# Macaron block: top-1 expert layer, causal attention, expert layer again

A Trainium2 kernel in raw Bass, and a series of changes to it. Each change is traced through the code, then its result is given.

The kernel runs `STAGES = (0, ATTN, 2)` over `x` held in SBUF: a top-1 mixture-of-experts layer, causal attention, and the same expert layer again. In an expert stage the Vector engine normalises each batch and chooses an expert and a slot row per token, and GpSimd scatters the rows into `slots` by indirect DMA. The sync queue then loads blocks of 128 slots for the expert matmuls, and GpSimd scatters the scaled results into `y_tok`. Attention walks over groups of four heads, with scores on the tensor engine, exponentials on the scalar engine and maxima on Vector. Engines are ordered only by semaphores that count upwards, many of them by batch, group or block, and `take_waits` puts a one-element add into the scratch row `taken` between some waits and the work behind them.

## The inputs

The reference program's inputs, by name, type and shape:

~~~text
L0_attn_x: float32 [8, 512, 128]
L0_attn_w_qkv: float32 [3, 16, 8, 128]
L0_attn_w_o: float32 [128, 128]
L0_ffn_W1: float32 [8, 128, 512]
L0_ffn_b1: float32 [8, 512]
L0_ffn_W2: float32 [8, 512, 128]
L0_ffn_b2: float32 [8, 128]
L0_ffn_Wr: float32 [128, 8]
L0_ffn_br: float32 [8]
~~~

## The kernel

This version passes the check below. Parts that the changes do not touch are left out, as marked.

~~~python
import concourse.bass as bass
from concourse import mybir
from contextlib import ExitStack
FP32 = mybir.dt.float32
BF16 = mybir.dt.bfloat16
I32 = mybir.dt.int32
ACT = mybir.ActivationFunctionType
ALU = mybir.AluOpType
X_AXIS = mybir.AxisListType.X
P = 128
def macaron_kernel(nc, x_in, w_qkv, w_o, W1, b1, W2, b2, Wr, br, out):
    BATCH, S, D = x_in.shape
    T = BATCH * S
    SC = S // P
    NT = T // P
    E, _, F = W1.shape
    FC = F // P
    NB = NT + E
    REGION = T + P
    SLOTS = E * REGION + E * P
    ROW, COL_ID, COL_GATE = D + 2, D, D + 1
    NO_TOKEN = 1 << 20
    EPS = 1e-5
    HEADS, DK = w_qkv.shape[1], w_qkv.shape[2]
    HG = 4
    NG = HEADS // HG
    GROUPS = BATCH * NG
    QP, KP = (0, 0, 0, 1, 1, 2), (0, 1, 2, 0, 1, 0)
    STACK = len(QP) * DK
    MAX_ROW = 96
    MASKED = -1e37
    QSCALE = float(DK) ** -0.5
    CONSTS = 11
    ATTN_CONSTS = 6
    ctx = ExitStack()
    with ctx:
        def sb(name, shape, dt=FP32):
            return ctx.enter_context(nc.sbuf_tensor(name, shape, dt))
        def sem(name):
            return ctx.enter_context(nc.semaphore(name))
        def sems(name, n=3):
            return [sem(f"{name}{i}") for i in range(n)]
        def ffn_sems(name):
            return {L: sem(f"{name}{L}") for L in (0, 2)}
        psum = ctx.enter_context(nc.psum_tensor("psum", [P, 8, 512], FP32))
# ... lines 46 to 60 left out
        before = sb("before", [P, P], BF16)
        ones_sq = sb("ones_sq", [P, P], BF16)
        rank_e = sb("rank_e", [P, E])
        region_e = sb("region_e", [P, E])
        iota_b = sb("iota_b", [P, NB])
        ones8 = sb("ones8", [P, E])
        taken = sb("taken", [1, 7 * BATCH + 2 * NB])
        minus_half = sb("minus_half", [P, SC])
        token_id = sb("token_id", [P, NT], I32)
        no_slot = sb("no_slot", [P, ROW])
        stats = sb("stats", [P, 2, SC, 6])
        mean_var = sb("mean_var", [P, 2, SC, 2])
        var = sb("var", [P, 2, SC])
# ... lines 74 to 126 left out
        slots = nc.dram_tensor("slots", [SLOTS, ROW], FP32, kind="Internal").ap()
        y_tok = [nc.dram_tensor(f"y_tok{L}", [T, D], FP32, kind="Internal").ap() for L in range(2)]
        y_tok = {0: y_tok[0], 2: y_tok[1]}
        stacks = nc.dram_tensor("stacks", [2, BATCH, HEADS, len(QP), DK, S], BF16, kind="Internal").ap()
# ... lines 131 to 213 left out
        TR, LG, RK = 0, 2, 4
        XT, HB, YB = 0, 2, 4
        MISC, ACC, ST, SM = 0, 1, 2, 4
        SM_UNITS = [[(0, 3, 0, 0), (1, 3, 1, 0)], [(2, 3, 0, 0), (3, 3, 1, 0)],
                    [(0, 2, 0, 0), (0, 0, 0, 3 * P), (1, 2, 1, 0), (1, 0, 1, 3 * P)],
                    [(2, 2, 0, 0), (2, 0, 0, 3 * P), (3, 2, 1, 0), (3, 0, 1, 3 * P)],
                    [(0, 1, 0, 0), (1, 1, 0, 2 * P), (2, 1, 1, 0), (3, 1, 1, 2 * P)]]
        ST_UNITS = [[(h, 0, 0)] for h in range(HG)] + [[(h, 1, 0), (h, 3, 3 * P)] for h in range(HG)] + \
                   [[(0, 2, 0), (1, 2, 2 * P)], [(2, 2, 0), (3, 2, 2 * P)]]
        def wait_past(eng, semaphore, value):
            if not isinstance(value, int) or value > 0:
                eng.wait_ge(semaphore, value)
        def take_waits(engine, i):
            engine.tensor_tensor(taken[:, bass.ds(i, 1)], ones8[0:1, 0:1], ones8[0:1, 0:1], ALU.add)
        def blocks_before(L):
            return NB if L == 2 and 0 in STAGES else 0
        def by_batch(eng, step):
            for q in range(2):
                step(q, q, q == 0, False)
            with eng.Fori(1, BATCH // 2 - 1) as j:
                for k in range(2):
                    step(j * 2 + k, k, False, False)
            for q in range(BATCH - 2, BATCH):
                step(q, q % 2, False, q == BATCH - 1)
# ... lines 238 to 247 left out
        def sp_blocks(sp, L):
            N0 = blocks_before(L)
            sp.wait_ge(tables_ready[L], 3)
            with sp.Fori(0, E) as e:
                row = sp.value_load(next_int[0:1, bass.ds(e, 1)], min_val=0, max_val=E * REGION - P)
                sp.dma_start(slots[bass.ds(row, P), :], no_slot[:]).then_inc(padded[L], 16)
            sp.wait_ge(padded[L], 16 * E)
            sp.wait_ge(spare_written, 16)
            for k in range(2 if L == 0 else 1):
                sp.wait_ge(scattered[L][k], 16 * SC * BATCH // (2 if L == 0 else 1))
            def load(b, k):
                row = sp.value_load(blk_row[0:1, bass.ds(b, 1)], min_val=0, max_val=SLOTS - P)
                sp.dma_start(xin[:, k, :], slots[bass.ds(row, P), :]).then_inc(xin_loaded[k], 16)
            for b in range(4):
                load(b, b)
            with sp.Fori(0, NB // 4 - 1) as j:
                for k in range(4):
                    b = j * 4 + k
                    sp.wait_ge(meta_ready, N0 + b + 1)
                    sp.wait_ge(x_transposed, N0 + b + 1)
                    load(b + 4, k)
        def sp_outputs(sp, L):
            for k in range(4):
                sp.wait_ge(y_sent[k], 4 * (blocks_before(L) + NB))
            def step(q, k, first, last):
                wait_past(sp, y_added[L], q - 1)
                sp.dma_start(y_in[:, k], y_tok[L][bass.ds(q * S, S), :].rearrange("(c p) d -> p c d", p=P)
                             ).then_inc(y_loaded[L][k], 16)
            by_batch(sp, step)
        def sp_attention(sp):
            def store_parts(b, k):
                sp.wait_ge(part2_ready, 2 * b + 2)
                for side, which in ((0, QP), (1, KP)):
                    for i, part in enumerate(which):
                        sp.dma_start(stacks[side, bass.ds(b, 1), :, i].rearrange("a h k s -> (a h) k s"),
                                     parts[:, k, side, part, :]).then_inc(parts_stored[k], 16)
            def step(q, k, first, last):
                if not (last or isinstance(q, int) and q == BATCH - 2):
                    sp.wait_ge(y_added[0], q + 1)
                    load_y(q + 2, k)
                store_parts(q, k)
            def load_y(q, k):
                sp.dma_start(y_in[:, k], y_tok[0][bass.ds(q * S, S), :].rearrange("(c p) d -> p c d", p=P)
                             ).then_inc(y_loaded[0][k], 16)
            if 0 in STAGES:
                for k in range(4):
                    sp.wait_ge(y_sent[k], 4 * NB)
                load_y(0, 0)
                load_y(1, 1)
                by_batch(sp, step)
            else:
                by_batch(sp, lambda q, k, first, last: store_parts(q, k))
            for k in range(2):
                sp.wait_ge(parts_stored[k], 16 * 2 * len(QP) * (BATCH // 2))
            def load_stack(b, k):
                for side, dst in ((0, q_stack), (1, k_stack)):
                    src = stacks[side, bass.ds(b, 1), k * HG:(k + 1) * HG]
                    sp.dma_start(dst[0:STACK, k], src.rearrange("a h i k s -> (i k) (a h) s")
                                 ).then_inc(stack_loaded[k], 16)
            def load_shift(k, G):
                sp.wait_ge(max_split, G + 1)
                for part in range(3):
                    sp.dma_start(q_stack[MAX_ROW + part:MAX_ROW + part + 1, k].rearrange("r h (c s) -> r (h c) s", c=SC),
                                 max_part[:, k, part, :]).then_inc(shift_loaded[k], 16)
            sp.wait_ge(stacks_zeroed, 3)
            for k in range(3):
                load_stack(0, k)
            load_shift(0, 0)
            def group(b, k, first, last):
                G = b * NG + k
                if not (last and k > 0):
                    wait_past(sp, st_ready, 10 * G)
                    load_stack(b if k == 0 else b + 1, (k + 3) % NG)
                if not (last and k == NG - 1):
                    load_shift((k + 1) % NG, G + 1)
            by_group(sp, group)
        @block.sync
        def _(sp):
            for q in range(BATCH):
                sp.dma_start(x[:, q * SC:(q + 1) * SC, :], x_in[q].rearrange("(c p) d -> p c d", p=P)
                             ).then_inc(x_loaded[min(q, 2)], 16)
                if q == 0:
                    sp.dma_start(wr[:], Wr).then_inc(router_loaded, 16)
                    sp.dma_start(br_all[:], br.partition_broadcast(P)).then_inc(router_loaded, 16)
                    sp.dma_start(b1_nat[:], b1.rearrange("e (c p) -> (e c) p", p=P)).then_inc(bias_loaded, 16)
                    sp.dma_start(b2_nat[:], b2).then_inc(bias_loaded, 16)
            sp.dma_start(wqkv_nat[:], w_qkv.rearrange("q h k m -> (h k) q m")).then_inc(attn_w_loaded, 16)
            sp.dma_start(wo_nat[:], w_o).then_inc(attn_w_loaded, 16)
            sp.dma_start(w1[:], W1.rearrange("e d f -> d e f")).then_inc(experts_loaded, 16)
            sp.dma_start(w2[:], W2.rearrange("e (c p) d -> p e c d", p=P)).then_inc(experts_loaded, 16)
            sp.wait_ge(consts_ready, CONSTS)
            sp.dma_start(slots[E * REGION:SLOTS, :].rearrange("(c p) d -> p c d", p=P),
                         no_slot[:].unsqueeze(1).to_broadcast([P, E, ROW])).then_inc(spare_written, 16)
            for L in STAGES:
                if L == ATTN:
                    sp_attention(sp)
                    continue
                if L == 0:
                    sp.wait_ge(b2_self, 5)
                    for part in range(3):
                        sp.dma_start(b2_rows[part:part + 1, :], b2_part[:, part, :]).then_inc(b2_placed, 16)
                sp_blocks(sp, L)
            if STAGES[-1] == ATTN:
                sp.wait_ge(proj_added, BATCH)
                sp.dma_start(out.rearrange("a (c p) d -> p (a c) d", p=P), x[:]).then_inc(out_stored, 16)
                sp.wait_ge(out_stored, 16)
            else:
                sp_outputs(sp, STAGES[-1])
                sp.wait_ge(out_stored, 16 * BATCH)
            sp.wait_ge(spare_written, 16)
        def pool_root(pool, L, q, k):
            pool.wait_ge(var_ready[L], q + 1)
            nc.gpsimd.tensor_tensor(root[:, k], var[:, k], minus_half[:], ALU.pow).then_inc(root_ready[L], 1)
        def pool_scatter(pool, L, q, k):
            pool.wait_ge(gate_ready[L], q + 1)
            pool.wait_ge(pos_ready[L], q + 1)
            take_waits(nc.gpsimd, L // 2 * BATCH + q)
            for i in range(SC):
                pool.indirect_dma_start(slots[0:E * REGION, :], bass.IndirectOffsetOnAxis(pos[:, k, i:i + 1], 0),
                                        xh[:, k, i, :], None).then_inc(scattered[L][k], 16)
        def pool_blocks(pool, L):
            N0 = blocks_before(L)
            with pool.Fori(0, NB // 4) as j:
                for k in range(4):
                    b = j * 4 + k
                    pool.wait_ge(y_id_ready, N0 + b + 1)
                    pool.wait_ge(y_copied, N0 + b + 1)
                    take_waits(nc.gpsimd, 5 * BATCH + 2 * BATCH + N0 + b)
                    pool.indirect_dma_start(y_tok[L], bass.IndirectOffsetOnAxis(yb[:, k, D:D + 1].bitcast(I32), 0),
                                            yb[:, k, 0:D], None, bounds_check=T - 1, oob_is_err=False
                                            ).then_inc(y_sent[k], 16)
        def pool_attention(pool):
            def qkv(q, k, first, last):
                if not last:
                    pool_root(pool, ATTN, q + 1, 1 - k)
                for side in range(2):
                    pool.wait_ge(part1_ready, 2 * q + side + 1)
                    nc.gpsimd.tensor_tensor(parts[:, k, side, 2, :], part_rest[:, k, side, :],
                                            parts[:, k, side, 1, :], ALU.subtract).then_inc(part2_ready, 1)
            pool_root(pool, ATTN, 0, 0)
            by_batch(pool, qkv)
            pool.wait_ge(v_copied, BATCH)
            def split_max(k, G):
                def after(n):
                    pool.wait_ge(split_self, 4 * G + n)
                pool.wait_ge(mt_copied, G + 1)
                nc.gpsimd.tensor_tensor(max_part[:, k, 0, :], neg_max[:], zero16[:], ALU.add).then_inc(split_self, 1)
                after(1)
                nc.gpsimd.tensor_tensor(max_rest[:, 0, :], neg_max[:], max_part[:, k, 0, :], ALU.subtract).then_inc(split_self, 1)
                after(2)
                nc.gpsimd.tensor_tensor(max_part[:, k, 1, :], max_rest[:, 0, :], zero16[:], ALU.add).then_inc(split_self, 1)
                after(3)
                nc.gpsimd.tensor_tensor(max_rest[:, 1, :], max_rest[:, 0, :], max_part[:, k, 1, :], ALU.subtract).then_inc(split_self, 1)
                after(4)
                nc.gpsimd.tensor_tensor(max_part[:, k, 2, :], max_rest[:, 1, :], zero16[:], ALU.add).then_inc(max_split, 1)
            def place_v(b, k, parity):
                nc.gpsimd.tensor_copy(v_stat[:, parity, :, :, 0:DK],
                                      vall[:, bass.ds(b * SC, SC), k * HG:(k + 1) * HG, :]).then_inc(v_placed, 1)
            split_max(0, 0)
            place_v(0, 0, 0)
            def group(b, k, first, last):
                G = b * NG + k
# ... lines 410 to 433 left out
            def link(ins):
                count[0] += 1
                ins.then_inc(pool_self, 1)
                pool.wait_ge(pool_self, count[0])
# ... lines 438 to 458 left out
                    def step(q, k, first, last):
                        pool_scatter(pool, 0, q, k)
                        if not (last or isinstance(q, int) and q == BATCH - 2):
                            pool_root(pool, 0, q + 2, k)
# ... lines 463 to 498 left out
        def act_attention(act):
# ... lines 500 to 530 left out
            def exps(G, units):
                for u in units:
                    act.wait_ge(st_ready, 10 * G + u + 1)
                    wait_past(act, pva_done if u < 4 else pvb_done if u < 8 else pvc_done, G)
                    nc.scalar.activation(probs[:, u, :], psum[:, ST + u % 2, :], ACT.Exp).then_inc(exp_done, 1)
            copy_max(0)
            def group(b, k, first, last):
                G = b * NG + k
# ... lines 539 to 559 left out
        def _(act):
            for L in STAGES:
                if L == 0:
                    def step(q, k, first, last):
                        act_exp(act, 0, q, k)
                        if not last:
                            act_tiles(act, 0, q + 1, 1 - k, TR + 1 - k)
# ... lines 567 to 573 left out
            if STAGES[-1] != ATTN:
                def store(q, k, first, last):
                    act.wait_ge(y_added[STAGES[-1]], q + 1)
                    act.dma_start(out[bass.ds(q, 1)].rearrange("a (c p) d -> p (a c) d", p=P),
                                  x[:, bass.ds(q * SC, SC), :]).then_inc(out_stored, 16)
                by_batch(act, store)
        @block.vector
        def _(dve):
            def linker(semaphore, turn, per_turn):
                done = [0]
                def link(ins, wait=True):
                    done[0] += 1
                    assert done[0] <= per_turn
                    ins.then_inc(semaphore, 1)
                    if wait:
                        dve.wait_ge(semaphore, turn * per_turn + done[0])
                return link
            tile_of = lambda ap, t: ap[:, bass.ds(t, 1), :].rearrange("p a d -> p (a d)")
            bc_e = lambda v: v.unsqueeze(2).to_broadcast([P, SC, E])
            bc_t = lambda v: v.unsqueeze(1).to_broadcast([P, SC, E])
            def norm_stats(L, q, k):
                link = linker(stats_self[L], q, 2 * SC)
                for i in range(SC):
                    link(nc.vector.bn_stats(stats[:, k, i, :], tile_of(x, q * SC + i)), wait=(i == SC - 1))
                take_waits(nc.vector, (2 + L) * BATCH + q)
                for i in range(SC):
                    link(nc.vector.bn_aggr(mean_var[:, k, i, :], stats[:, k, i, :]), wait=(i == SC - 1))
                nc.vector.tensor_scalar(var[:, k], mean_var[:, k, :, 1], EPS, None, ALU.add).then_inc(var_ready[L], 1)
            def norm_apply(L, q, k, reader, read):
                link = linker(newton_self[L], q, 4)
                dve.wait_ge(root_ready[L], q + 1)
                link(nc.vector.tensor_tensor(newton[:, k], var[:, k], root[:, k], ALU.mult))
                link(nc.vector.tensor_tensor(newton[:, k], newton[:, k], root[:, k], ALU.mult))
                link(nc.vector.tensor_scalar(newton[:, k], newton[:, k], -0.5, 1.5, ALU.mult, ALU.add))
                link(nc.vector.tensor_tensor(rstd[:, k], root[:, k], newton[:, k], ALU.mult))
                wait_past(dve, reader, read)
                for i in range(SC):
                    nc.vector.tensor_scalar(xh[:, k, i, 0:D], tile_of(x, q * SC + i),
                                            mean_var[:, k, i, 0:1], rstd[:, k, i:i + 1],
                                            ALU.subtract, ALU.mult).then_inc(xh_ready[L], 1)
            def choose(L, q, k, bank):
                link = linker(route_self[L], q, 5)
                dve.wait_ge(logits_ready[L], q + 1)
                lg = psum[:, bank, 0:SC * E].rearrange("p (t e) -> p t e", e=E)
                link(nc.vector.tensor_tensor(logits[:, k], lg, bc_t(br_all[:]), ALU.add))
                link(nc.vector.tensor_reduce(tok[:, k, 0], logits[:, k], X_AXIS, ALU.max))
                nc.vector.tensor_tensor(shifted[:, k], logits[:, k], bc_e(tok[:, k, 0]), ALU.subtract
                                        ).then_inc(shifted_ready[L], 1)
                dve.wait_ge(shifted_ready[L], q + 1)
                link(nc.vector.tensor_scalar(cand[:, k], shifted[:, k], 0.0, None, ALU.is_ge))
                link(nc.vector.tensor_tensor(cand[:, k], cand[:, k], bc_t(rank_e[:]), ALU.mult))
                link(nc.vector.tensor_reduce(tok[:, k, 1], cand[:, k], X_AXIS, ALU.max))
                nc.vector.tensor_tensor(onehot[:, k], bc_t(rank_e[:]), bc_e(tok[:, k, 1]), ALU.is_equal
                                        ).then_inc(onehot_ready[L], 1)
            def place(L, q, k, bank):
                link = linker(pos_self[L], q, 6)
                dve.wait_ge(exp_ready[L], q + 1)
                link(nc.vector.tensor_reduce(tok[:, k, 2], expd[:, k], X_AXIS, ALU.add))
                link(nc.vector.reciprocal(tok[:, k, 3], tok[:, k, 2]))
                nc.vector.tensor_scalar(xh[:, k, :, COL_GATE], tok[:, k, 3], 0.5, None, ALU.mult).then_inc(gate_ready[L], 1)
                link(nc.vector.tensor_copy(xh[:, k, :, COL_ID].bitcast(I32), token_id[:, bass.ds(q * SC, SC)]))
                dve.wait_ge(ranks_ready[L], q + 1)
                ranks = psum[:, bank, 0:SC * E].rearrange("p (t e) -> p t e", e=E)
                link(nc.vector.tensor_tensor(slot[:, k], ranks, bc_t(next_slot[:]), ALU.add))
                link(nc.vector.tensor_tensor(slot[:, k], slot[:, k], onehot[:, k], ALU.mult))
                link(nc.vector.tensor_tensor(next_slot[:], psum[:, bank, SC * E:SC * E + E], next_slot[:], ALU.add))
                with nc.allow_low_precision(reason="whole numbers, exact in int32"):
                    nc.vector.tensor_reduce(pos[:, k], slot[:, k], X_AXIS, ALU.add).then_inc(pos_ready[L], 1)
            def tables(L):
                link = linker(table_self[L], 0, 16)
                blk, end, gap, cnt = (per_e[:, i, :] for i in range(4))
                nc.vector.tensor_copy(next_int[:], next_slot[:]).then_inc(tables_ready[L], 1)
                link(nc.vector.tensor_tensor(cnt, next_slot[:], region_e[:], ALU.subtract))
                link(nc.vector.tensor_scalar(per_e_int[:, 0, :], cnt, float(P - 1), None, ALU.add))
                link(nc.vector.tensor_scalar(per_e_int[:, 1, :], per_e_int[:, 0, :], 7, None, ALU.arith_shift_right))
                link(nc.vector.tensor_copy(blk, per_e_int[:, 1, :]))
                link(nc.vector.tensor_tensor_scan(end, ones8[:], blk, 0.0, ALU.mult, ALU.add))
                link(nc.vector.tensor_scalar(gap, blk, -float(P), float(REGION), ALU.mult, ALU.add))
                link(nc.vector.tensor_tensor(blk_cmp[:], end.unsqueeze(1).to_broadcast([P, NB, E]),
                                             iota_b[:].unsqueeze(2).to_broadcast([P, NB, E]), ALU.is_le))
                link(nc.vector.tensor_reduce(blk_e[:], blk_cmp[:], X_AXIS, ALU.add))
                link(nc.vector.tensor_scalar(blk_e[:], blk_e[:], float(E - 1), None, ALU.min))
                nc.vector.tensor_copy(blk_expert[:], blk_e[:]).then_inc(tables_ready[L], 1)
                link(nc.vector.tensor_tensor(blk_add[:], blk_cmp[:], gap.unsqueeze(1).to_broadcast([P, NB, E]), ALU.mult))
                link(nc.vector.tensor_reduce(blk_at[:], blk_add[:], X_AXIS, ALU.add))
                link(nc.vector.tensor_scalar(blk_e[:], iota_b[:], float(P), None, ALU.mult))
                link(nc.vector.tensor_tensor(blk_at[:], blk_at[:], blk_e[:], ALU.add))
                nc.vector.tensor_copy(blk_row[:], blk_at[:]).then_inc(tables_ready[L], 1)
            def blocks(L):
                N0 = blocks_before(L)
                def stage_w1(b, k, k4):
                    e = dve.value_load(blk_expert[0:1, bass.ds(b, 1)], min_val=0, max_val=E - 1)
                    wait_past(dve, h_ready, N0 + b - 1)
                    nc.vector.tensor_copy(b1_now[:, k4], b1T[:, bass.ds(e, 1), :].rearrange("p a c -> p (a c)")
                                          ).then_inc(b1_staged, 1)
                    nc.vector.tensor_copy(w1_now[:, k, :], w1[:, bass.ds(e, 1), :].rearrange("p a f -> p (a f)")
                                          ).then_inc(w1_staged, 1)
                def copy_xT(b, k, k4):
                    dve.wait_ge(x_transposed, N0 + b + 1)
                    nc.vector.tensor_copy(xT[:, k, :], psum[:, XT + k, 0:P]).then_inc(xT_ready, 1)
                    nc.vector.tensor_copy(meta[:, k4].bitcast(I32), xin[:, k4, COL_ID:COL_GATE + 1].bitcast(I32)
                                          ).then_inc(meta_ready, 1)
                def copy_y(b, k, k4):
                    if not isinstance(b, int) or N0 + b >= 4:
                        dve.wait_ge(y_sent[k4], 4 * N0 + (b - k4) * 4)
                    dve.wait_ge(meta_ready, N0 + b + 1)
                    nc.vector.tensor_copy(yb[:, k4, D:D + 1].bitcast(I32), meta[:, k4, 0:1].bitcast(I32)
                                          ).then_inc(y_id_ready, 1)
                    dve.wait_ge(y_ready, N0 + b + 1)
                    nc.vector.tensor_scalar(yb[:, k4, 0:D], psum[:, YB + k, 0:D], meta[:, k4, 1:2], None, ALU.mult
                                            ).then_inc(y_copied, 1)
                def step(i, m):
                    copy_xT(i + 1, (m + 1) % 2, (m + 1) % 4)
                    stage_w1(i + 2, m % 2, (m + 2) % 4)
                    copy_y(i - 1, (m - 1) % 2, (m - 1) % 4)
# ... lines 689 to 703 left out
            def add_y(L, q, k):
                dve.wait_ge(y_loaded[L][k], turns(q, k, 16))
                xq = x[:, bass.ds(q * SC, SC), :]
                nc.vector.tensor_tensor(xq, y_in[:, k], xq, ALU.add).then_inc(y_added[L], 1)
            def attention():
                def rests(q, k):
                    for side in range(2):
# ... lines 711 to 713 left out
                        nc.vector.scalar_tensor_tensor(part_rest[:, k, side, :], psum[:, 2 + 2 * side + k, :],
                                                       QSCALE if side == 0 else 1.0, parts[:, k, side, 0, :],
                                                       ALU.mult, ALU.subtract).then_inc(rest_ready, 1)
                def arrive(q, k):
                    if 0 in STAGES:
                        add_y(0, q, k)
                        dve.wait_ge(y_added[0], q + 1)
                        take_waits(nc.vector, 5 * BATCH + q)
                    norm_stats(ATTN, q, k)
                def apply(q, k):
                    norm_apply(ATTN, q, k, tiles_transposed[ATTN], q - 1)
                def qkv(q, k, first, last):
                    if not last:
                        apply(q + 1, 1 - k)
# ... lines 728 to 738 left out
                def reduce_unit(G, u, k, parity):
                    dve.wait_ge(sm_ready, 5 * G + u + 1)
                    two = psum[:, SM + 2 * parity:SM + 2 * parity + 2, :]
                    if u < 2:
                        last = nc.vector.tensor_reduce(row_max[:, k, 2 * u:2 * u + 2, 3], two, X_AXIS, ALU.max)
                    elif u < 4:
                        h = 2 * (u - 2)
                        nc.vector.tensor_reduce(row_max[:, k, h:h + 2, 2], two[:, :, 0:3 * P], X_AXIS, ALU.max)
                        last = nc.vector.tensor_reduce(row_max[:, k, h:h + 2, 0], two[:, :, 3 * P:4 * P], X_AXIS, ALU.max)
                    else:
                        last = nc.vector.tensor_reduce(row_max[:, k, :, 1],
                                                       two.rearrange("p a (h t) -> p (a h) t", h=2), X_AXIS, ALU.max)
                    last.then_inc(sm_reduced, 1)
                def normalise(b, k):
                    G = b * NG + k
                    dve.wait_ge(accT_ready, G + 1)
                    heads = psum[:, MISC, :].rearrange("p (c h r) -> p c h r", c=SC, h=HG)
                    nc.vector.reciprocal(recip[:], heads[:, :, :, DK]).then_inc(recip_ready, 1)
                    dve.wait_ge(recip_ready, G + 1)
                    if k == 0:
                        wait_past(dve, catT_ready, b)
                    nc.vector.tensor_tensor(cat[:, :, k * HG * DK:(k + 1) * HG * DK].rearrange("p c (h d) -> p c h d", h=HG),
                                            heads[:, :, :, 0:DK],
                                            recip[:].unsqueeze(3).to_broadcast([P, SC, HG, DK]), ALU.mult
                                            ).then_inc(cat_ready, 1)
                def add_projection(b):
                    dve.wait_ge(proj_ready, b + 1)
                    xb = x[:, bass.ds(b * SC, SC), :].rearrange("p c d -> p (c d)")
                    nc.vector.tensor_tensor(xb, psum[:, MISC, :], xb, ALU.add).then_inc(proj_added, 1)
                def stats2(b):
                    dve.wait_ge(proj_added, b + 1)
                    take_waits(nc.vector, 6 * BATCH + b)
                    norm_stats(2, b, 0)
                def apply2(b):
                    norm_apply(2, b, 0, scattered[2][0], b * (16 * SC))
                def place2(b):
                    place(2, b, 0, MISC)
                if FRONT2:
                    nc.vector.tensor_copy(next_slot[:], region_e[:])
                for G in range(2):
                    for u in range(5):
                        reduce_unit(G, u, G, (5 * G + u) % 2)
                def group(b, k, first, last):
                    G = b * NG + k
                    more = not (last and k >= NG - 2)
                    front = FRONT2 and not first
                    for u in range(5):
                        if more:
                            reduce_unit(G + 2, u, (k + 2) % NG, (5 * k + u) % 2)
                        if front and k == 2 and u == 0:
                            apply2(b - 1)
                        if u == 1 and not (first and k == 0):
                            normalise(b if k else b - 1, (k - 1) % NG)
                        if front and k == 3 and u == 3:
                            place2(b - 1)
                        if front and k == 2 and u == 4:
                            choose(2, b - 1, 0, MISC)
                        if u == 4 and k == 1 and not first:
                            add_projection(b - 1)
                            if front:
                                stats2(b - 1)
                by_group(dve, group)
                normalise(BATCH - 1, NG - 1)
                add_projection(BATCH - 1)
                if FRONT2:
# ... lines 804 to 806 left out
                    place2(BATCH - 1)
                dve.wait_ge(proj_added, BATCH)
            nc.vector.memset(q_stack[:].bitcast(FP32), 0.0).then_inc(stacks_zeroed, 1)
            nc.vector.memset(k_stack[0:MAX_ROW].bitcast(FP32), 0.0).then_inc(stacks_zeroed, 1)
            nc.vector.memset(k_stack[MAX_ROW:P], 1.0).then_inc(stacks_zeroed, 1)
            dve.wait_ge(consts_ready, CONSTS)
            for L in STAGES:
                if L == 0:
                    nc.vector.tensor_copy(next_slot[:], region_e[:])
                    for q in range(2):
                        dve.wait_ge(x_loaded[q], 16)
                        norm_stats(0, q, q)
                        if q == 0:
                            norm_apply(0, 0, 0, None, 0)
                    link = linker(b2_self, 0, 5)
                    dve.wait_ge(bias_loaded, 32)
                    for part in range(3):
                        src = b2_nat if part == 0 else b2_rest
                        link(nc.vector.tensor_copy(b2_part[:, part, :], src[:]))
                        if part < 2:
                            link(nc.vector.tensor_tensor(b2_rest[:], src[:], b2_part[:, part, :], ALU.subtract))
                    dve.wait_ge(x_loaded[2], 16 * (BATCH - 2))
                    dve.wait_ge(router_loaded, 32)
                    def step(q, k, first, last):
                        choose(0, q, k, LG + k)
                        if not last:
                            norm_apply(0, q + 1, 1 - k, scattered[0][1 - k],
                                       0 if isinstance(q, int) and q < 1 else turns(q + 1, 1 - k, 16 * SC) - 16 * SC)
                        place(0, q, k, RK + k)
                        if not (last or isinstance(q, int) and q == BATCH - 2):
                            norm_stats(0, q + 2, k)
                    by_batch(dve, step)
                    tables(0)
                    dve.wait_ge(b1_transposed, 1)
                    nc.vector.tensor_copy(b1T[:], psum[:, 6, 0:E * FC].rearrange("p (e c) -> p e c", c=FC)).then_inc(b1_ready, 1)
                    dve.wait_ge(b1_ready, 1)
                    dve.wait_ge(tables_ready[0], 3)
                    dve.wait_ge(experts_loaded, 32)
                    blocks(0)
                elif L == ATTN:
# ... lines 847 to 850 left out
                else:
                    tables(L)
                    dve.wait_ge(tables_ready[L], 3)
                    blocks(L)
            if STAGES[-1] != ATTN:
# ... lines 856 to 879 left out
        def pe_blocks(pe, L):
            N0 = blocks_before(L)
            def x_transpose(b, k, k4, turn):
                pe.wait_ge(xin_loaded[k4], 4 * N0 + (turn + 1) * 16)
                nc.tensor.transpose(psum[:, XT + k, 0:P], xin[:, k4, 0:D], ident[:]).then_inc(x_transposed, 1)
            def layer1(b, k):
                pe.wait_ge(w1_staged, N0 + b + 1)
                pe.wait_ge(xT_ready, N0 + b + 1)
                for c in range(FC):
                    last = nc.tensor.matmul(psum[:, HB + k, c * P:(c + 1) * P], w1_now[:, k, c * P:(c + 1) * P],
                                            xT[:, k, :], start=True, stop=True)
                last.then_inc(h_ready, 1)
            def layer2(b, k):
                e = pe.value_load(blk_expert[0:1, bass.ds(b, 1)], min_val=0, max_val=E - 1)
                if not isinstance(b, int) or N0 + b >= 2:
                    pe.wait_ge(y_copied, N0 + b - 1)
                nc.tensor.matmul(psum[:, YB + k, 0:D], ones3[:], b2_rows[:, bass.ds(e * D, D)],
                                 start=True, stop=False)
# ... lines 898 to 903 left out
            def step(i, m, turn):
                layer1(i, m % 2)
                x_transpose(i + 1, (m + 1) % 2, (m + 1) % 4, turn)
                layer2(i - 1, (m - 1) % 2)
# ... lines 908 to 922 left out
        def pe_attention(pe):
# ... lines 924 to 951 left out
            def scores_by_query(G, u, k, parity):
                if u == 0:
                    pe.wait_ge(stack_loaded[k], arrived(G, k, 32))
                wait_past(pe, sm_reduced, 5 * G + u - 1)
                for h, c, bank, col in SM_UNITS[u]:
                    n = (c + 1) * P
                    o = psum[:, SM + 2 * parity + bank, col:col + n]
                    nc.tensor.matmul(o, q_stack[0:MAX_ROW, k, h, c * P:n], k_stack[0:MAX_ROW, k, h, 0:n],
                                     start=True, stop=False)
                    last = nc.tensor.matmul(o[:, n - P:n], ident_b[:], mask_q[:], start=False, stop=True)
                last.then_inc(sm_ready, 1)
            def transpose_max(G, k):
                pe.wait_ge(sm_reduced, 5 * G + 5)
                nc.tensor.transpose(psum[0:HG * SC, MISC, 0:P], row_max[:, k].rearrange("p h c -> p (h c)"),
                                    ident[:]).then_inc(mt_ready, 1)
            def scores_by_key(G, k, units):
                for u in units:
                    if u == 0:
                        pe.wait_ge(shift_loaded[k], arrived(G, k, 48))
                    wait_past(pe, exp_done, 10 * G + u - 1)
                    for h, j, col in ST_UNITS[u]:
                        n = S - j * P
                        o = psum[:, ST + u % 2, col:col + n]
                        nc.tensor.matmul(o, k_stack[:, k, h, j * P:(j + 1) * P], q_stack[:, k, h, j * P:S],
                                         start=True, stop=False)
                        last = nc.tensor.matmul(o[:, 0:P], ident_b[:], mask_k[:], start=False, stop=True)
                    last.then_inc(st_ready, 1)
# ... lines 979 to 987 left out
            def weigh_a(G, parity):
                wait_past(pe, acc_copied, G)
                pe.wait_ge(v_placed, G + 1)
                weigh_v(G, parity, [(0, lambda h: h, lambda h: 0)], 4, pva_done)
# ... lines 992 to 995 left out
            def transpose_acc(G):
                pe.wait_ge(acc_copied, G + 1)
                for c in range(SC):
                    last = nc.tensor.transpose(psum[:, MISC, c * P:(c + 1) * P], acc[:, c * P:(c + 1) * P], ident[:])
                last.then_inc(accT_ready, 1)
# ... lines 1001 to 1004 left out
            def project(b):
                pe.wait_ge(catT_copied, b + 1)
                for c in range(SC):
                    last = nc.tensor.matmul(psum[:, MISC, c * P:(c + 1) * P], catT[:, c * P:(c + 1) * P], woT[:],
# ... lines 1009 to 1014 left out
            def group(b, k, first, last):
                G = b * NG + k
                old = not (first and k == 0)
                more = not (last and k >= NG - 2)
                front = FRONT2 and not first
                def by_query(u):
                    if more:
                        scores_by_query(G + 2, u, (k + 2) % NG, (5 * k + u) % 2)
                if first and k == 0:
                    pe.wait_ge(mt_copied, 1)
                elif k == 1 and not first:
                    pe.wait_ge(catT_copied, b)
                elif k == 2 and not first:
                    pe.wait_ge(proj_added, b)
                elif k == 3 and front:
                    pe.wait_ge(shifted_ready[2], b)
                else:
                    wait_past(pe, cat_ready, G - 1)
                    if k == 0 and front:
                        wait_past(pe, pos_ready[2], b - 1)
                if not (last and k == NG - 1):
                    transpose_max(G + 1, (k + 1) % NG)
                scores_by_key(G, k, (0, 1))
                if old:
                    weigh_c(G - 1, (k - 1) % 2)
                by_query(0)
                scores_by_key(G, k, (2, 3))
                by_query(1)
                if old:
                    wait_past(pe, mt_copied, GROUPS if last and k == NG - 1 else G + 2)
                    transpose_acc(G - 1)
                scores_by_key(G, k, (4, 5))
                weigh_a(G, k % 2)
                by_query(2)
                if front and k == 2:
                    pe.wait_ge(cat_ready, G)
                    pe_transpose_batch(pe, 2, b - 1, 0, MISC)
                if front and k == 3:
                    pe.wait_ge(cat_ready, G)
                    pe_ranks(pe, 2, b - 1, 0, MISC)
                scores_by_key(G, k, (6, 7))
                by_query(3)
                if not first:
                    if k == 0:
                        pe.wait_ge(cat_ready, G)
                        transpose_cat(b - 1)
                    if k == 1:
                        pe.wait_ge(cat_ready, G)
                        project(b - 1)
                    if front and k == 2:
# ... lines 1065 to 1070 left out
            if FRONT2:
                pe.wait_ge(pos_ready[2], BATCH - 1)
            else:
                pe.wait_ge(cat_ready, GROUPS - 1)
            transpose_acc(GROUPS - 1)
            pe.wait_ge(cat_ready, GROUPS)
            transpose_cat(BATCH - 1)
            project(BATCH - 1)
            if FRONT2:
                pe.wait_ge(proj_added, BATCH)
                pe_transpose_batch(pe, 2, BATCH - 1, 0, MISC)
                pe_router(pe, 2, BATCH - 1, 0, MISC)
                pe.wait_ge(shifted_ready[2], BATCH)
                pe_ranks(pe, 2, BATCH - 1, 0, MISC)
        @block.tensor
        def _(pe):
            pe.wait_ge(consts_ready, CONSTS)
            for L in STAGES:
                if L == 0:
                    pe.wait_ge(bias_loaded, 32)
                    nc.tensor.transpose(psum[:, 6, 0:E * FC], b1_nat[:], ident[0:E * FC, 0:E * FC]).then_inc(b1_transposed, 1)
                    pe_transpose_batch(pe, 0, 0, 0, TR)
                    pe.wait_ge(router_loaded, 32)
                    pe_router(pe, 0, 0, 0, LG)
                    def step(q, k, first, last):
                        if not last:
                            pe_transpose_batch(pe, 0, q + 1, 1 - k, TR + 1 - k)
                        pe_ranks(pe, 0, q, k, RK + k)
                        if not last:
                            pe_router(pe, 0, q + 1, 1 - k, LG + 1 - k)
# ... lines 1101 to 1106 left out
ATTN = 1
STAGES = (0, ATTN, 2)
FRONT2 = True
_INS = ["L0_attn_x", "L0_attn_w_qkv", "L0_attn_w_o", "L0_ffn_W1", "L0_ffn_b1", "L0_ffn_W2", "L0_ffn_b2",
        "L0_ffn_Wr", "L0_ffn_br"]
def kernel(**inputs):
# ... lines 1113 to 1117 left out
    for name in _INS:
        a = np.ascontiguousarray(inputs[name])
        arrays[f"in_{name}"] = a
        args.append(nc.dram_tensor(f"in_{name}", a.shape, mybir.dt.from_np(a.dtype), kind="ExternalInput").ap())
    shape = inputs["L0_attn_x"].shape
    args.append(nc.dram_tensor("out_x", shape, FP32, kind="ExternalOutput").ap())
# ... lines 1124 to 1127 left out
~~~

## The check

Each version is built for the chip and then run in the instruction-level simulator with its race detector on. The run must end, and the outputs must be finite and agree with the reference within bounds. A version can fail by a data race (a PSUM bank conflict among them), a semaphore race, a deadlock, NaN or inf, wrong values, a read of memory that it has not written, or a refusal by the build. The simulator fills memory that was never written with NaN and refuses most reads of bytes that still belong to an earlier tile.

## Change 1, to the kernel above

~~~diff
--- before.py
+++ after.py
@@ -64,7 +64,6 @@
         region_e = sb("region_e", [P, E])
         iota_b = sb("iota_b", [P, NB])
         ones8 = sb("ones8", [P, E])
-        taken = sb("taken", [1, 7 * BATCH + 2 * NB])
         minus_half = sb("minus_half", [P, SC])
         token_id = sb("token_id", [P, NT], I32)
         no_slot = sb("no_slot", [P, ROW])
@@ -223,8 +222,6 @@
         def wait_past(eng, semaphore, value):
             if not isinstance(value, int) or value > 0:
                 eng.wait_ge(semaphore, value)
-        def take_waits(engine, i):
-            engine.tensor_tensor(taken[:, bass.ds(i, 1)], ones8[0:1, 0:1], ones8[0:1, 0:1], ALU.add)
         def blocks_before(L):
             return NB if L == 2 and 0 in STAGES else 0
         def by_batch(eng, step):
@@ -361,8 +358,8 @@
         def pool_scatter(pool, L, q, k):
             pool.wait_ge(gate_ready[L], q + 1)
             pool.wait_ge(pos_ready[L], q + 1)
-            take_waits(nc.gpsimd, L // 2 * BATCH + q)
             for i in range(SC):
+                pool.wait_ge(consts_ready, CONSTS)
                 pool.indirect_dma_start(slots[0:E * REGION, :], bass.IndirectOffsetOnAxis(pos[:, k, i:i + 1], 0),
                                         xh[:, k, i, :], None).then_inc(scattered[L][k], 16)
         def pool_blocks(pool, L):
@@ -370,9 +367,9 @@
             with pool.Fori(0, NB // 4) as j:
                 for k in range(4):
                     b = j * 4 + k
+                    pool.wait_ge(y_copied, N0 + b + 1)
                     pool.wait_ge(y_id_ready, N0 + b + 1)
-                    pool.wait_ge(y_copied, N0 + b + 1)
-                    take_waits(nc.gpsimd, 5 * BATCH + 2 * BATCH + N0 + b)
+                    pool.wait_ge(tables_ready[L], 3)
                     pool.indirect_dma_start(y_tok[L], bass.IndirectOffsetOnAxis(yb[:, k, D:D + 1].bitcast(I32), 0),
                                             yb[:, k, 0:D], None, bounds_check=T - 1, oob_is_err=False
                                             ).then_inc(y_sent[k], 16)
@@ -595,7 +592,6 @@
                 link = linker(stats_self[L], q, 2 * SC)
                 for i in range(SC):
                     link(nc.vector.bn_stats(stats[:, k, i, :], tile_of(x, q * SC + i)), wait=(i == SC - 1))
-                take_waits(nc.vector, (2 + L) * BATCH + q)
                 for i in range(SC):
                     link(nc.vector.bn_aggr(mean_var[:, k, i, :], stats[:, k, i, :]), wait=(i == SC - 1))
                 nc.vector.tensor_scalar(var[:, k], mean_var[:, k, :, 1], EPS, None, ALU.add).then_inc(var_ready[L], 1)
@@ -718,7 +714,6 @@
                     if 0 in STAGES:
                         add_y(0, q, k)
                         dve.wait_ge(y_added[0], q + 1)
-                        take_waits(nc.vector, 5 * BATCH + q)
                     norm_stats(ATTN, q, k)
                 def apply(q, k):
                     norm_apply(ATTN, q, k, tiles_transposed[ATTN], q - 1)
@@ -767,14 +762,14 @@
                     nc.vector.tensor_tensor(xb, psum[:, MISC, :], xb, ALU.add).then_inc(proj_added, 1)
                 def stats2(b):
                     dve.wait_ge(proj_added, b + 1)
-                    take_waits(nc.vector, 6 * BATCH + b)
                     norm_stats(2, b, 0)
                 def apply2(b):
                     norm_apply(2, b, 0, scattered[2][0], b * (16 * SC))
                 def place2(b):
                     place(2, b, 0, MISC)
                 if FRONT2:
-                    nc.vector.tensor_copy(next_slot[:], region_e[:])
+                    nc.vector.tensor_copy(next_slot[:], region_e[:]).then_inc(stats_self[2], 0) if False else \
+                        nc.vector.tensor_copy(next_slot[:], region_e[:])
                 for G in range(2):
                     for u in range(5):
                         reduce_unit(G, u, G, (5 * G + u) % 2)
~~~

The change deletes taken and take_waits, puts waits on consts_ready and tables_ready[L] before the indirect DMAs, and swaps the waits in pool_blocks. Two things are to be checked: whether the waits alone hold each indirect_dma_start until its pos, xh and yb bytes are written, and whether the stats_self[L] and proj_added waits alone order the bn_stats and bn_aggr reads behind the writes they need.

`pool_scatter` still waits for `gate_ready[L]` and `pos_ready[L]` at `q + 1`. Each rises once per batch in `place`, on the gate column and on `pos`. The id column is linked through `pos_self`, and `norm_apply` wrote columns `0:D` earlier on the Vector queue, which the Trainium skill's PSUM page calls a strict FIFO. So `pos_ready` covers `xh` and `pos`. In `pool_blocks` the two writes of `yb` raise `y_id_ready` and `y_copied` themselves, and both are waited for, in either order. The added waits cannot block: Vector passes `consts_ready` at 11 before its stages, and `tables_ready[L]` at 3 before `blocks(L)`.

One turn of `norm_stats` adds `2 * SC` to `stats_self[L]`, so the wait at `q * 2 * SC + SC` needs all SC `bn_stats` before the first `bn_aggr`. The input `x` is covered by `x_loaded` in stage 0, by `y_added[0]` at `q + 1` in `arrive`, and by `proj_added` at `b + 1` in `stats2`. The deleted add touched only `taken` and `ones8`. The `if False else` expression issues the same plain copy.

Verdict: it passes the check.

Result: the version passed the check.

## Change 2, on top of change 1

~~~diff
--- before.py
+++ after.py
@@ -64,6 +64,7 @@
         region_e = sb("region_e", [P, E])
         iota_b = sb("iota_b", [P, NB])
         ones8 = sb("ones8", [P, E])
+        taken = sb("taken", [1, 2])
         minus_half = sb("minus_half", [P, SC])
         token_id = sb("token_id", [P, NT], I32)
         no_slot = sb("no_slot", [P, ROW])
@@ -222,6 +223,8 @@
         def wait_past(eng, semaphore, value):
             if not isinstance(value, int) or value > 0:
                 eng.wait_ge(semaphore, value)
+        def take_waits(engine, i):
+            engine.tensor_tensor(taken[:, i:i + 1], ones8[0:1, 0:1], ones8[0:1, 0:1], ALU.add)
         def blocks_before(L):
             return NB if L == 2 and 0 in STAGES else 0
         def by_batch(eng, step):
@@ -358,8 +361,8 @@
         def pool_scatter(pool, L, q, k):
             pool.wait_ge(gate_ready[L], q + 1)
             pool.wait_ge(pos_ready[L], q + 1)
+            take_waits(nc.gpsimd, 0)
             for i in range(SC):
-                pool.wait_ge(consts_ready, CONSTS)
                 pool.indirect_dma_start(slots[0:E * REGION, :], bass.IndirectOffsetOnAxis(pos[:, k, i:i + 1], 0),
                                         xh[:, k, i, :], None).then_inc(scattered[L][k], 16)
         def pool_blocks(pool, L):
@@ -367,9 +370,9 @@
             with pool.Fori(0, NB // 4) as j:
                 for k in range(4):
                     b = j * 4 + k
+                    pool.wait_ge(y_id_ready, N0 + b + 1)
                     pool.wait_ge(y_copied, N0 + b + 1)
-                    pool.wait_ge(y_id_ready, N0 + b + 1)
-                    pool.wait_ge(tables_ready[L], 3)
+                    take_waits(nc.gpsimd, 0)
                     pool.indirect_dma_start(y_tok[L], bass.IndirectOffsetOnAxis(yb[:, k, D:D + 1].bitcast(I32), 0),
                                             yb[:, k, 0:D], None, bounds_check=T - 1, oob_is_err=False
                                             ).then_inc(y_sent[k], 16)
@@ -592,6 +595,7 @@
                 link = linker(stats_self[L], q, 2 * SC)
                 for i in range(SC):
                     link(nc.vector.bn_stats(stats[:, k, i, :], tile_of(x, q * SC + i)), wait=(i == SC - 1))
+                take_waits(nc.vector, 1)
                 for i in range(SC):
                     link(nc.vector.bn_aggr(mean_var[:, k, i, :], stats[:, k, i, :]), wait=(i == SC - 1))
                 nc.vector.tensor_scalar(var[:, k], mean_var[:, k, :, 1], EPS, None, ALU.add).then_inc(var_ready[L], 1)
@@ -714,6 +718,7 @@
                     if 0 in STAGES:
                         add_y(0, q, k)
                         dve.wait_ge(y_added[0], q + 1)
+                        take_waits(nc.vector, 1)
                     norm_stats(ATTN, q, k)
                 def apply(q, k):
                     norm_apply(ATTN, q, k, tiles_transposed[ATTN], q - 1)
@@ -762,14 +767,14 @@
                     nc.vector.tensor_tensor(xb, psum[:, MISC, :], xb, ALU.add).then_inc(proj_added, 1)
                 def stats2(b):
                     dve.wait_ge(proj_added, b + 1)
+                    take_waits(nc.vector, 1)
                     norm_stats(2, b, 0)
                 def apply2(b):
                     norm_apply(2, b, 0, scattered[2][0], b * (16 * SC))
                 def place2(b):
                     place(2, b, 0, MISC)
                 if FRONT2:
-                    nc.vector.tensor_copy(next_slot[:], region_e[:]).then_inc(stats_self[2], 0) if False else \
-                        nc.vector.tensor_copy(next_slot[:], region_e[:])
+                    nc.vector.tensor_copy(next_slot[:], region_e[:])
                 for G in range(2):
                     for u in range(5):
                         reduce_unit(G, u, G, (5 * G + u) % 2)
~~~

The change restores take_waits with a two-column taken, column 0 for every GpSimd call and column 1 for every Vector call, and drops the stand-in waits. Two things are to be checked: whether successive GpSimd writes of column 0 in pool_scatter and pool_blocks are ordered by a completed wait, and whether successive Vector writes of column 1 in arrive, stats2 and norm_stats are so ordered.

`take_waits(nc.gpsimd, 0)` carries no `then_inc`, so in this kernel only a later Pool instruction's increment can show its write done before the next. Through `q = BATCH - 3` the step goes on to `pool_root(pool, 0, q + 2, k)`, raising `root_ready[0]` to q + 3. Vector's `norm_apply` of batch q + 2 waits for that count before `place` of batch q + 1 raises `pos_ready[0]`, which orders the next write. At `BATCH - 2` the step skips `pool_root`, and Vector's last turn skips `norm_apply`. The last scatter's waits then cover nothing Pool issued after the previous write, so column 0 of `taken` is written twice unordered. `pool_blocks` repeats the fault between neighbouring blocks, but its blocks come after all stage 0 scatters.

Column 1 holds: `norm_stats` waits on `stats_self[L]` for `bn_stats` and again for `bn_aggr`, each issued behind a write of it on Vector's FIFO.

A chip would not be harmed: nothing reads `taken`, both writes carry the same sum, and partition 0 belongs to one Q7 core, which the Trainium skill's TensorE page calls strict FIFO.

Verdict: it fails with a data race.

Result: the version failed with a data race.

~~~text
RaceCondition: Single-core race (core 0)
WRITE(taken) without proper synchronization with prior op WRITE(taken) which is Pool instruction #58, but this WRITE is only synchronized with Pool instructions through #57.
Prior Instruction I-975 :  PL TensorTensor wait:S[pos_ready0]>=7 out=[dt.float32@taken_set:[[2, 1], [1, 1]]] in=[dt.float32@ones8_set:[[8, 1], [1, 1]], dt.float32@ones8_set:[[8, 1], [1, 1]]] op=AluOpType.add 
Current Instruction I-990 :  PL TensorTensor wait:S[pos_ready0]>=8 out=[dt.float32@taken_set:[[2, 1], [1, 1]]] in=[dt.float32@ones8_set:[[8, 1], [1, 1]], dt.float32@ones8_set:[[8, 1], [1, 1]]] op=AluOpType.add 
~~~

## Change 3, to the kernel above

~~~diff
--- before.py
+++ after.py
@@ -361,7 +361,7 @@
         def pool_scatter(pool, L, q, k):
             pool.wait_ge(gate_ready[L], q + 1)
             pool.wait_ge(pos_ready[L], q + 1)
-            take_waits(nc.gpsimd, L // 2 * BATCH + q)
+            take_waits(nc.gpsimd, 0)
             for i in range(SC):
                 pool.indirect_dma_start(slots[0:E * REGION, :], bass.IndirectOffsetOnAxis(pos[:, k, i:i + 1], 0),
                                         xh[:, k, i, :], None).then_inc(scattered[L][k], 16)
~~~

The change makes every take_waits call in pool_scatter write column 0 of taken instead of one column per batch and layer. Two things are to be checked: whether each GpSimd write of that column is ordered by a wait behind the previous call's write, and whether the gate_ready[L] and pos_ready[L] waits still hold the indirect DMAs' reads of xh and pos.

The add in `take_waits` has no semaphore of its own. In stage 0, Pool's step for q issues `pool_scatter`, then `pool_root` for q + 2 unless q is one of the last two batches. That root raises `root_ready[0]` to q + 3. Vector waits for it in `norm_apply` of batch q + 2, ahead of the `place` that lets Pool past `pos_ready[0]` at q + 2. So each write through `BATCH - 3` is known complete before the next.

After the write at `BATCH - 2` no root follows. Vector's final turn runs `choose` and `place` without `norm_apply`, so its newest knowledge of Pool is the root of batch `BATCH - 1`, issued before that write. The scatter DMAs' `scattered[0]` increments are not waited for in between either. Pool's write at `BATCH - 1` hits the same column unordered, a race on `taken`. Silicon would not suffer: one Q7 core writes partition 0 in FIFO order, both sums are equal, and nothing reads them.

The DMAs' own reads are safe: `gate_ready[L]` and `pos_ready[L]` at `q + 1` still stand ahead of them, and `place` raises the later of them, `pos_ready[L]`, after its `xh` and `pos` writes.

Verdict: it fails with a data race.

Result: the version failed with a data race.

~~~text
RaceCondition: Single-core race (core 0)
WRITE(taken) without proper synchronization with prior op WRITE(taken) which is Pool instruction #58, but this WRITE is only synchronized with Pool instructions through #57.
Prior Instruction I-975 :  PL TensorTensor wait:S[pos_ready0]>=7 out=[dt.float32@taken_set:[[136, 1], [1, 1]]] in=[dt.float32@ones8_set:[[8, 1], [1, 1]], dt.float32@ones8_set:[[8, 1], [1, 1]]] op=AluOpType.add 
Current Instruction I-990 :  PL TensorTensor wait:S[pos_ready0]>=8 out=[dt.float32@taken_set:[[136, 1], [1, 1]]] in=[dt.float32@ones8_set:[[8, 1], [1, 1]], dt.float32@ones8_set:[[8, 1], [1, 1]]] op=AluOpType.add 
~~~

## Change 4, to the kernel above

~~~diff
--- before.py
+++ after.py
@@ -718,7 +718,7 @@
                     if 0 in STAGES:
                         add_y(0, q, k)
                         dve.wait_ge(y_added[0], q + 1)
-                        take_waits(nc.vector, 5 * BATCH + q)
+                        take_waits(nc.vector, 1)
                     norm_stats(ATTN, q, k)
                 def apply(q, k):
                     norm_apply(ATTN, q, k, tiles_transposed[ATTN], q - 1)
@@ -767,7 +767,7 @@
                     nc.vector.tensor_tensor(xb, psum[:, MISC, :], xb, ALU.add).then_inc(proj_added, 1)
                 def stats2(b):
                     dve.wait_ge(proj_added, b + 1)
-                    take_waits(nc.vector, 6 * BATCH + b)
+                    take_waits(nc.vector, 1)
                     norm_stats(2, b, 0)
                 def apply2(b):
                     norm_apply(2, b, 0, scattered[2][0], b * (16 * SC))
~~~

The change makes the take_waits calls in arrive and stats2 write column 1 of taken instead of one column per batch. Two things are to be checked: whether the GpSimd write of column 1 from pool_scatter at L = 0, q = 1 is ordered before the first Vector write there, and whether successive Vector writes of that column are ordered by completed waits.

GpSimd writes column 1 once, in `pool_scatter` at L = 0, q = 1; stage 2 uses columns from `BATCH` up, and `pool_blocks` starts at `7 * BATCH`. After that scatter the same Pool step issues `pool_root` for batch 3, raising `root_ready[0]` to 4. Completion there needs all eight Q7 cores, by the Trainium skill's GPSIMD page, and each core is in order, so the column 1 write is finished too. Vector waits for that count in `norm_apply` of batch 3, inside stage 0, before any `arrive`. The cross-engine pair is ordered.

On Vector, every `arrive` and every `stats2` goes from its write of column 1 straight into `norm_stats`. That issues SC `bn_stats` and waits for `stats_self[L]` at `turn * 2 * SC + SC`, then waits again after `bn_aggr`. Each turn adds exactly `2 * SC`, so the first wait needs this turn's `bn_stats`, issued behind the write on a strict FIFO. The next write of column 1 lies beyond that wait, also from the last `arrive` to the first `stats2`. The add inside `norm_stats` uses columns from `2 * BATCH` up, so it never meets column 1.

Verdict: it passes the check.

Result: the version passed the check.
